# AdaLN block with gated long convolutions and capacity-limited expert routing

A Trainium2 kernel in raw Bass, and a series of changes to it. Each change is traced through the code, then its result is given.

The kernel runs one block over four rows of 1024 tokens: modulation and normalisation, a qkv projection, a long convolution through DFT matmuls, a per-head Toeplitz mix, an output projection, and an expert layer whose slots are assigned by a threshold search. PE does the matmuls and transposes into the eight banks of `ps`, ACT and DVE read PSUM back, Pool shares the SBUF arithmetic and does the gathers, and SP issues most of the loads. Most SBUF buffers are views of one `arena`, reused from stage to stage, and `stage_end` makes each engine drain, add one to `stage_done[k]` and wait for 5. Inside a stage, counting semaphores order producers and consumers across engines. On DVE, `Chain.link` gives an instruction an increment and waits for it, and `chain.loop` checks that each loop trip makes a fixed number of links.

## The inputs

The reference program's inputs, by name, type and shape:

~~~text
L0_attn_u: float32 [4, 1024, 256]
L0_attn_Wq: float32 [256, 256]
L0_attn_bq: float32 [256]
L0_attn_Wk: float32 [256, 256]
L0_attn_bk: float32 [256]
L0_attn_Wv: float32 [256, 256]
L0_attn_bv: float32 [256]
L0_attn_ssm_k_kernel: float32 [256, 512]
L0_attn_ssm_k_D: float32 [256]
L0_attn_ssm_kernel: float32 [32, 512]
L0_attn_D: float32 [32]
L0_attn_Wo: float32 [256, 256]
L0_attn_bo: float32 [256]
L0_ffn_Wr: float32 [256, 8]
L0_ffn_W1: float32 [8, 256, 1024]
L0_ffn_W2: float32 [8, 1024, 256]
L0_c: float32 [4, 256]
L0_wmod: float32 [256, 1536]
~~~

## The kernel

This version passes the check below. Parts that the changes do not touch are left out, as marked.

~~~python
from contextlib import ExitStack, contextmanager
import numpy as np
import concourse.bass as bass
from concourse import mybir
ALU = mybir.AluOpType
ACT = mybir.ActivationFunctionType
AX = mybir.AxisListType
F32 = mybir.dt.float32
I32 = mybir.dt.int32
U32 = mybir.dt.uint32
F32R = mybir.dt.float32r
P = 128
B, L, D = 4, 1024, 256
TB = L // P
TILES = B * TB
DC = D // P
NJ = 8
HEADS = D // NJ
TAPS = 512
HALF = TAPS
FREQS = 2 * HALF
JT = FREQS // P
JR = JT // 2
JP = JT // 2
CT = HALF // P
BY_PARITY = (*range(0, CT, 2), *range(1, CT, 2))
OFFS = TAPS // P + 1
TOEP = OFFS * P
PAD = P + TAPS + P
E, F, TOPK = 8, 1024, 2
TOKENS = B * L
CAP = -(-TOKENS * TOPK * 5 // (4 * E))
SLOTS = E * CAP
FC = F // P
GROUP = 256
GT = GROUP // P
GROUPS = CAP // GROUP
PAIRS = (E - 2) // 2
FIRST, PAIR, LAST = range(GROUPS), range(GROUPS, 3 * GROUPS), range(GROUPS, 2 * GROUPS)
PIECE = 512
PIECES = 2 * DC * F // PIECE
PASSES = ((0, 0), (0, 1), (1, 0))
ROUNDS = 5
BITS = 30
LOGIT_BANK = (6, 6, 4, 5)
MODS = 6
SA, CA, GA, SB, CB, GB = range(MODS)
EPS = 1e-5
BANK = 512
ARENA = 27648
SPLIT = 184
def constants():
# ... lines 53 to 60 left out
    return {
# ... lines 62 to 67 left out
        "digit_int": np.tile(np.append(4 ** np.arange(BITS // 2 - 1, -1, -1)[:, None] * np.arange(1, 4), [0, 0, 0]).astype(np.int32), (P, 1)),
        "digit_unit": np.tile((4.0 ** np.arange(BITS // 2 - 1, -1, -1)).astype(np.float32), (P, 1)),
        "expert_id": np.tile(np.arange(E, dtype=np.float32), (P, 1)),
# ... lines 71 to 73 left out
class Chain:
    def __init__(self, eng, sem):
        self.eng, self.sem, self.base, self.n = eng, sem, 0, 0
    def link(self, instruction):
        self.n += 1
        instruction.then_inc(self.sem, 1)
        self.eng.wait_ge(self.sem, self.base + self.n)
    @contextmanager
    def loop(self, times, per):
        start = self.base + self.n
        with self.eng.Fori(0, times) as i:
            self.base, self.n = i * per + start, 0
            yield i
            assert self.n == per, (self.n, per)
        self.base, self.n = start + times * per, 0
def adaln_block(nc, u, w_qkv, b_all, k_taps, kD, ssm, sD, w_out, Wr, W1, W2, cT, wmod, K, out):
    with ExitStack() as ctx:
        def sb(name, shape, dt=F32):
            return ctx.enter_context(nc.sbuf_tensor(name, shape, dt))
        def sem(name):
            return ctx.enter_context(nc.semaphore(name))
# ... lines 95 to 97 left out
        ps = ctx.enter_context(nc.psum_tensor("ps", [P, 8, BANK], F32))
        def parts(name, start, shape):
            size = int(np.prod(shape[1:]))
            return parts_at(name, (start, start + size), shape)
        def parts_at(name, starts, shape):
            return [nc.alloc_sbuf_tensor_at(f"{name}_{part}", shape, F32R, offset=arena_at + 4 * start)
                    for start, part in zip(starts, ("high", "low"))]
        def region(start, size):
            return arena[:, start:start + size]
# ... lines 107 to 123 left out
        bias = region(BI0, 1024)
        dft = region(FT, 2048).rearrange("p (c m) -> p c m", c=CT)
        idft = region(IT, 2048).rearrange("p (j t) -> p j t", j=JP)
        kk_spec = region(KK0, 2048).rearrange("p (j e) -> p j e", j=JT)
        parity_spec = region(WQ0, 4096).rearrange("p (j h e) -> p j h e", j=JT, h=2)
        spec = region(R1, 4096).rearrange("p (j h e) -> p j h e", j=JT, h=2)
        folded_prod = region(R2, 4096).rearrange("p (j h e) -> p j h e", j=JT, h=2)
        tmp = [region(T0 + 2048 * i, 2048).rearrange("p (j h e) -> p j h e", j=JR, h=2) for i in range(2)]
        k_stage = region(FT + 2048, 2048).rearrange("p (c e) -> p c e", c=TB)
        kv_buf = [region(R1 + 2048 * i, 2048).rearrange("p (t i j) -> p t i j", t=TILES, i=NJ) for i in range(2)]
        kv_parts = [parts(f"kv{i}", FT + 4096 * i, [P, 2048]) for i in range(2)]
        toep_raw = [region(WQ0 + TOEP * i, TOEP) for i in range(2)]
        toep_parts = [parts(f"toep{i}", start, [P, TOEP]) for i, start in enumerate((KK0, MA0))]
# ... lines 137 to 199 left out
        mod_dram = nc.dram_tensor("mod_scratch", [B, 4 * D], F32)
        ssm_dram = nc.dram_tensor("ssm_scratch", [HEADS, PAD], F32)
        xe_dram = nc.dram_tensor("xe_scratch", [SLOTS + TOKENS, D], F32)
        ye_dram = nc.dram_tensor("ye_scratch", [SLOTS, D], F32)
# ... lines 204 to 218 left out
            sem(n) for n in ("w_qkv_high", "w_qkv_low", "h_full_ready", "hT_low"))
        var_ready, std_ready, x_shift_ready, h_ready, hT_psum, hT_high, qkv_psum, qkv_ready = (
            sem(n) for n in ("var_ready", "std_ready", "x_shift_ready", "h_ready", "hT_psum", "hT_high", "qkv_psum",
                             "qkv_ready"))
        spec_psum, spec_ready, parity_used, conv_psum, conv_ready, k_turned = (
            sem(n) for n in ("spec_psum", "spec_ready", "parity_used", "conv_psum", "conv_ready", "k_turned"))
        fold_ready = [sem(f"fold_ready{parity}") for parity in range(2)]
        toep_in = [sem(f"toep_in{i}") for i in range(2)]
        toep_high, toep_low, kv_ready, kv_high, kv_low, mix_psum, mix_read, zero_set, xe_zeroed, mod_d_in = (
            sem(n) for n in ("toep_high", "toep_low", "kv_ready", "kv_high", "kv_low", "mix_psum", "mix_read", "zero_set", "xe_zeroed", "mod_d_in"))
        x_again_in = [sem(f"x_again_in{i}") for i in range(2)]
        wo_ready, x_ready, yT_psum, yT_ready, attn_psum, x2_ready, var2_ready, std2_ready = (
            sem(n) for n in ("wo_ready", "x_ready", "yT_psum", "yT_ready", "attn_psum", "x2_ready",
# ... lines 232 to 251 left out
        def rows_of(b, lo, hi):
            return tile_view[:, :, bass.ds(b, 1), lo:hi].rearrange("p t o n -> p t (o n)")
        def mod_of(table, b, m, shape):
            return table[:, bass.ds(b, 1), m, :].to_broadcast(shape)
        ALL = [P, TB, D]
        HALF_ROW = TB // 2
        u_tiles = u.rearrange("b (t p) d -> b p t d", p=P)
        out_tiles = out.rearrange("b (t p) d -> b p t d", p=P)
        def stage_end(eng, k):
            eng.drain().then_inc(stage_done[k], 1)
            eng.wait_ge(stage_done[k], 5)
        def backwards(v):
            last = v[:, v.shape[1] - 1:v.shape[1]]
            return bass.AP(last.tensor, last.offset, [last.ap[0], [-1, v.shape[1]]])
        kv_flat = [region(R1 + 2048 * i, 2048) for i in range(2)]
        def parity_tiles(v, parity):
            return v.rearrange("p (j o) h e -> p o j h e", o=2)[:, parity]
        kk_parity_view = kk_parity.rearrange("p (j h e) -> p j h e", j=JT, h=1)
        kk_view = kk_spec.unsqueeze(2)
        real, imag = slice(0, JR), slice(JR, JT)
        def join_parities(engine, dst, src, part, e):
            even, odd = (parity_tiles(src[:, part, :, e], o) for o in range(2))
            mid = part.start + JR // 2
            engine.tensor_tensor(dst[:, part.start:mid, :, e], even, odd, ALU.add)
            return engine.tensor_tensor(dst[:, mid:part.stop, :, e], even, odd, ALU.subtract)
        def spectral_product(eng, engine, link, b, e, width):
            eng.wait_ge(spec_ready, JT * b + JT + 4)
            join_parities(engine, spec, parity_spec, real, e)
            link(join_parities(engine, spec, parity_spec, imag, e))
            eng.sem_inc(parity_used, 1)
            for i, (to, source) in enumerate(((real, imag), (imag, real))):
                factor = sign[:, 1 - i:2 - i]
                if engine is nc.vector:
                    last = engine.scalar_tensor_tensor(spec[:, to, 1, e], spec[:, source, 0, e], factor, spec[:, to, 1, e],
                                                       ALU.mult, ALU.add)
                else:
                    last = engine.tensor_scalar(tmp[i][:, :, 0, e], spec[:, source, 0, e], factor, None, ALU.mult)
            link(last)
            if engine is nc.gpsimd:
                for i, to in enumerate((real, imag)):
                    last = engine.tensor_tensor(spec[:, to, 1, e], spec[:, to, 1, e], tmp[i][:, :, 0, e], ALU.add)
                link(last)
            shape = [P, JR, 2, width]
            k_re, k_im = (kk_view[:, part, :, e].to_broadcast(shape) for part in (real, imag))
            s_re, s_im, t0, t1 = spec[:, real, :, e], spec[:, imag, :, e], tmp[0][:, :, :, e], tmp[1][:, :, :, e]
            engine.tensor_tensor(t0, k_re, s_re, ALU.mult)
            link(engine.tensor_tensor(t1, k_im, s_im, ALU.mult))
            link(engine.tensor_tensor(t0, t0, t1, ALU.subtract))
            engine.tensor_tensor(t1, k_re, s_im, ALU.mult)
            link(engine.tensor_tensor(s_re, k_im, s_re, ALU.mult))
            link(engine.tensor_tensor(s_im, t1, s_re, ALU.add))
            for parity, op in enumerate((ALU.add, ALU.subtract)):
                if b >= 1:
                    eng.wait_ge(conv_psum, CT * (b - 1) + (parity + 1) * CT // 2)
                for part, v in enumerate((t0, s_im)):
                    j = parity * JP + part * JP // 2
                    last = engine.tensor_tensor(folded_prod[:, j:j + JP // 2, :, e], v[:, 0:JP // 2], v[:, JP // 2:JP], op)
                link(last)
                eng.sem_inc(fold_ready[parity], 1)
        def w_piece(q, part, piece):
            table = (w1_parts if piece < PIECES // 2 else w2_parts)[q][part]
            start = PIECE * (piece % (PIECES // 2))
            return table[:, start:start + PIECE].rearrange("p (s f) -> p s f", f=D)
        def raw_piece(q, piece):
            return w_raw[q][:, 2 * piece:2 * piece + 2]
        block = ctx.enter_context(nc.Block())
        @block.sync
        def _(sp):
# ... lines 320 to 322 left out
            sp.dma_start(x_buf[0], u_tiles[0]).then_inc(x_in[0], 16)
            sp.dma_start(ident[:], K["ident"]).then_inc(ident_in, 16)
            sp.dma_start(kkT.rearrange("p (c o) e -> p c (o e)", o=2),
                         k_taps.rearrange("(c p o) e -> p c (o e)", p=P, o=2)).then_inc(kk_in, 16)
            sp.dma_start(dft, K["dft"].rearrange("(c p) m -> p c m", p=P)).then_inc(dft_in, 16)
            sp.dma_start(x_buf[1], u_tiles[1]).then_inc(x_in[1], 16)
            sp.dma_start(wqkvT, w_qkv.rearrange("(c p) n -> p c n", p=P)).then_inc(w_qkv_in, 16)
            sp.dma_start(bias, b_all.to_broadcast([P, 4 * D])).then_inc(bias_in, 16)
            sp.wait_ge(ssm_ready, 2)
            sp.dma_start(ssm_dram[:, :], ssm_pad[0:HEADS, :]).then_inc(ssm_out, 16)
            sp.dma_start(idft, K["idft"].rearrange("(j p) t -> p j t", p=P)).then_inc(idft_in, 16)
            for dst, name in ((sign, "sign"), (group_ones, "group_ones"),
                              (group_before, "group_before"), (digit_int, "digit_int"),
                              (digit_unit, "digit_unit"), (expert_id, "expert_id"),
                              (slot_base, "slot_base"), (trash_slot, "trash_slot")):
                sp.dma_start(dst[:], K[name]).then_inc(consts_in, 16)
            sp.dma_start(wr_sb[:], Wr.rearrange("(c p) e -> p c e", p=P)).then_inc(consts_in, 16)
            for b in range(2, B):
                sp.wait_ge(hT_psum, 4 * (b - 1))
# ... lines 342 to 349 left out
            def load_toeplitz(h):
                shifted = bass.AP(ssm_dram, h * PAD, [[1, P], [1, TOEP]])
                sp.dma_start(toep_raw[h % 2], shifted).then_inc(toep_in[h % 2], 16)
            with sp.Fori(0, B) as b:
                for parity in range(2):
                    sp.wait_ge(conv_ready, CT * b + CT + (parity + 1) * CT // 2)
                    for half in range(2):
                        dst = tile_view[parity::2, half::2, bass.ds(b, 1), 2 * D:3 * D].rearrange("p t o n -> p t (o n)")
                        sp.dma_start(dst, k_stage[half * P // 2:(half + 1) * P // 2, parity::2]).then_inc(k_turned, 16)
            sp.wait_ge(parity_used, 2 * B + 2)
            load_toeplitz(0)
# ... lines 361 to 363 left out
            for h in range(HEADS):
# ... lines 365 to 367 left out
                if h == 1:
                    sp.dma_start(woT, w_out.rearrange("(c p) n -> p c n", p=P)).then_inc(wo_in, 16)
                    for b in range(B):
                        sp.dma_start(mod_d[:, b].rearrange("p m d -> p (m d)"),
                                     mod_dram[b:b + 1, :].to_broadcast([P, 4 * D])).then_inc(mod_d_in, 16)
                    sp.wait_ge(zero_set, 1)
                if 1 <= h <= 10:
# ... lines 375 to 388 left out
            def load_weights(e, q):
                for c in range(DC):
                    sp.dma_start(w_raw[q][:, 4 * c:4 * c + 4],
                                 w1_rows[bass.ds(e, 1), :, c].rearrange("o p s f -> (o p) s f")).then_inc(w_in[q], 16)
                sp.dma_start(w_raw[q][:, 8:16],
                             w2_rows[bass.ds(e, 1)].rearrange("o p c n -> (o p) c n")).then_inc(w_in[q], 16)
            def load_rows(n, s):
                sp.wait_ge(xeT_psum, n + 1)
                sp.dma_start(xe[s], xe_rows[bass.ds(n, 1)].rearrange("o p t d -> (o p) t d")).then_inc(xe_in[s], 16)
            def store_rows(n, s):
                sp.wait_ge(ye_ready, n + 1)
                sp.dma_start(ye_rows[bass.ds(n, 1)].rearrange("o p t d -> (o p) t d"), y_sb[s]).then_inc(ye_out[s], 16)
            def groups(pair, ks):
                for k in ks:
# ... lines 403 to 428 left out
        def _(pool):
# ... lines 430 to 469 left out
            def prepare_row(b):
                s = b % 2
                if b >= 2:
                    pool.wait_ge(x2_ready, b - 1)
                nc.gpsimd.tensor_tensor(wo_gated[s], woT, mod_d[:, b, 0:1, :].to_broadcast([P, DC, D]), ALU.mult).then_inc(wo_ready, 1)
                nc.gpsimd.tensor_tensor(bo_gated[s], bias[:, 3 * D:4 * D], mod_d[:, b, 0, :], ALU.mult).then_inc(wo_ready, 1)
                pool.wait_ge(wo_ready, 2 * b + 2)
                pool.wait_ge(x_again_in[s], 16 * (b // 2 + 1))
                nc.gpsimd.tensor_tensor(x_again[s], x_again[s], bo_gated[s].unsqueeze(1).to_broadcast(ALL), ALU.add).then_inc(x_ready, 1)
# ... lines 479 to 482 left out
            def shift_rows(b):
                pool.wait_ge(scaled2, b + 1)
                h2 = rows_of(b, 2 * D, 3 * D)
                nc.gpsimd.tensor_tensor(h2, h2, mod_d[:, b, 1:2, :].to_broadcast(ALL), ALU.add).then_inc(h2_ready, 1)
# ... lines 487 to 493 left out
            def weights_low(e, q, pieces):
                for piece in pieces:
                    pool.wait_ge(w_high, PIECES * e + piece + 1)
                    nc.gpsimd.tensor_tensor(w_piece(q, 1, piece), raw_piece(q, piece), w_piece(q, 0, piece).bitcast(F32),
                                            ALU.subtract).then_inc(w_low, 1)
# ... lines 499 to 513 left out
            def gather(r, tile, source, signal):
                nc.gpsimd.indirect_dma_start(
                    qkv[:, tile, 2 * D * (1 - r):2 * D * (1 - r) + D], None, source,
                    bass.IndirectOffsetOnAxis(ap=from_slot[r][:, tile:tile + 1], axis=0)).then_inc(signal, 16)
            def wait_stored(groups):
                for s in range(2):
                    pool.wait_ge(ye_out[s], 16 * ((groups + 1 - s) // 2 + 1))
# ... lines 521 to 539 left out
        def _(act):
            def copy(dst, src):
                return nc.scalar.activation(dst, src, ACT.Copy)
            act.wait_ge(c_in, 16)
            nc.scalar.activation(c_exp[:], c_sb[:], ACT.Exp, scale=-1.0).then_inc(exp_c, 1)
            act.wait_ge(eps_set, 1)
            def normalize_x(b):
# ... lines 547 to 554 left out
            def h_high(b):
                for g in range(4):
                    half, dc = g // 2, g % 2
                    act.wait_ge(h_full_ready, 4 * b + g + 1)
                    copy(hT_parts[b % 2][0][:, dc, half * BANK:(half + 1) * BANK], h_full[g % 2]).then_inc(hT_high, 1)
# ... lines 560 to 573 left out
            def spec_out(b):
                for j in range(JT):
                    act.wait_ge(spec_psum, JT * b + j + 1)
                    if j == 0:
                        act.wait_ge(parity_used, 2 * b + 2)
                    copy(parity_spec[:, j].rearrange("p h e -> p (h e)"), ps[:, j % 4]).then_inc(spec_ready, 1)
            def conv_out(b):
                for i, c in enumerate(BY_PARITY):
                    act.wait_ge(conv_psum, CT * b + i + 1)
                    if i == 0:
                        act.wait_ge(k_turned, 64 * b + 64)
                    copy(k_stage[:, c::CT], ps[:, 4 + c].rearrange("p (h e) -> p h e", h=2)).then_inc(conv_ready, 1)
            spec_out(0)
            spec_out(1)
# ... lines 588 to 604 left out
            def y_turned(b):
                for g in range(4):
                    act.wait_ge(yT_psum, 4 * b + g + 1)
                    copy(yT[:, g // 2, (g % 2) * BANK:(g % 2 + 1) * BANK], ps[:, 4 + g % 2]).then_inc(yT_ready, 1)
            def normalize(b):
                act.wait_ge(var2_ready, b + 1)
                nc.scalar.activation(std[:], mean_var[:, :, 1], ACT.Sqrt, bias=eps[:]).then_inc(std2_ready, 1)
                act.wait_ge(shift_ready, b + 1)
                for t in range(TB):
                    last = nc.scalar.activation(tile_view[:, t, b, 2 * D:3 * D], tile_view[:, t, b, D:2 * D], ACT.Identity,
                                                scale=std[:, t:t + 1], bias=shift[:, t:t + 1])
                last.then_inc(norm2_ready, 1)
            def h2_turned(b):
                for g in range(4):
                    dc = g // 2
                    act.wait_ge(h2T_psum, 4 * b + g + 1)
                    nc.scalar.activation(h2T[:, dc, (g % 2) * BANK:(g % 2 + 1) * BANK], ps[:, 6 + g % 2], ACT.Identity,
                                         scale=modT[:, 3, dc, b:b + 1], bias=modT[:, 1, dc, b:b + 1]).then_inc(h2T_ready, 1)
            def exponentials(b):
                act.wait_ge(centred, b + 1)
                of_row = [v.rearrange("p (t b) e -> p t b e", b=B)[:, :, b] for v in (probs, logits)]
                nc.scalar.activation(*of_row, ACT.Exp).then_inc(exp_done, 1)
            y_turned(0)
            y_turned(1)
            normalize(0)
            for b in range(B):
                h2_turned(b)
                if b + 2 < B:
                    y_turned(b + 2)
                if b + 1 < B:
                    normalize(b + 1)
                if b + 2 < B:
                    exponentials(b)
            for b in (B - 2, B - 1):
                exponentials(b)
            stage_end(act, 3)
            def weights_high(e, q, pieces):
                for piece in pieces:
                    copy(w_piece(q, 0, piece), raw_piece(q, piece)).then_inc(w_high, 1)
            for e in range(2):
                act.wait_ge(w_in[e], 48)
                weights_high(e, e, range(PIECES))
            stage_end(act, 4)
            def weight_rows(b):
                act.wait_ge(low_rows_in[b], 16 * TB)
                for t in range(TB):
                    tile = t * B + b
                    row = qkv[:, tile, 2 * D:3 * D]
                    last = nc.scalar.activation(row, row, ACT.Copy, scale=weight[0][:, tile:tile + 1])
                last.then_inc(weighted, 1)
# ... lines 655 to 678 left out
        def _(dve):
            chain = Chain(dve, chain_v)
            link = chain.link
            def tt(o, a, b_, op):
                return nc.vector.tensor_tensor(o, a, b_, op)
            def tile_stats(b, t):
                return nc.vector.bn_stats(stats[:, t, :], x_buf[b % 2][:, t, :])
            def row_stats(b):
                dve.wait_ge(x_in[b % 2], 16 * (b // 2 + 1))
                for t in range(TB):
                    last = tile_stats(b, t)
                link(last)
            def finish_stats(b):
                if b >= 1:
                    dve.wait_ge(h_ready, b)
                for t in range(TB):
                    last = nc.vector.bn_aggr(mean_var[:, t, :], stats[:, t, :])
                last.then_inc(var_ready, 1)
                dve.wait_ge(std_ready, b + 1)
                link(nc.vector.reciprocal(std[:], std[:]))
                dve.wait_ge(var_ready, b + 1)
                nc.vector.scalar_tensor_tensor(shift[:], mean_var[:, :, 0], -1.0, std[:], ALU.mult, ALU.mult).then_inc(x_shift_ready, 1)
                dve.wait_ge(x_shift_ready, b + 1)
            def h_rows(b):
                for g in range(4):
                    dc = g % 2
                    dve.wait_ge(hT_psum, 4 * b + g + 1)
                    if 4 * b + g >= 2:
                        dve.wait_ge(hT_low, 4 * b + g - 1)
                    nc.vector.tensor_scalar(h_full[g % 2], ps[:, g], modT[:, 2, dc, b:b + 1], modT[:, 0, dc, b:b + 1],
                                            ALU.mult, ALU.add).then_inc(h_full_ready, 1)
            def clamp(m):
                v = mod_row[0:B, m * D:(m + 1) * D]
                link(nc.vector.tensor_scalar(clamp_b[0:B, :], v, -1.0, None, ALU.mult))
                nc.vector.tensor_scalar(clamp_a[0:B, :], v, 0.0, 2.0, ALU.is_ge, ALU.mult)
                link(tt(clamp_b[0:B, :], clamp_b[0:B, :], v, ALU.max))
                nc.vector.tensor_scalar_max(clamp_b[0:B, :], clamp_b[0:B, :], 0.25)
                link(nc.vector.tensor_scalar_add(clamp_a[0:B, :], clamp_a[0:B, :], -1.0))
                link(tt(v, clamp_a[0:B, :], clamp_b[0:B, :], ALU.mult))
# ... lines 718 to 742 left out
                dve.sem_inc(ye_out[s], 16)
            nc.vector.memset(eps[:], EPS).then_inc(eps_set, 1)
            dve.wait_ge(exp_c, 1)
            link(nc.vector.tensor_scalar_add(c_exp[:], c_exp[:], 1.0))
            link(nc.vector.reciprocal(c_exp[:], c_exp[:]))
            tt(siluT[:], c_sb[:], c_exp[:], ALU.mult).then_inc(siluT_ready, 1)
            row_stats(0)
            finish_stats(0)
            dve.wait_ge(modT_psum, 1)
            nc.vector.tensor_copy(modT[:, 0:2], modT_ps[:, 0:2]).then_inc(modT_ready, 1)
            nc.vector.tensor_scalar_add(modT[:, 2:4], modT_ps[:, 2:4], 1.0).then_inc(modT_ready, 1)
            dve.wait_ge(mod_psum, 2)
            nc.vector.tensor_copy(mod_row[0:B, :], ps[0:B, 1:3].rearrange("p a n -> p (a n)")).then_inc(mod_read, 1)
            dve.wait_ge(mod_read, 1)
            row_stats(1)
            h_rows(0)
            finish_stats(1)
            v = mod_row[0:B, 2 * D:3 * D]
            link(nc.vector.tensor_scalar_add(v, v, 1.0))
            dve.wait_ge(bias_in, 16)
            for b in range(B):
                qkv_out(b)
                if b + 2 < B:
# ... lines 766 to 775 left out
            def products(h, s):
                for g in range(4):
                    tiles = slice(8 * g, 8 * g + 8)
                    k_i = qkv[:, tiles, bass.ds(h * NJ + 2 * D, NJ)].unsqueeze(3).to_broadcast([P, 8, NJ, NJ])
                    v_j = qkv[:, tiles, bass.ds(h * NJ + D, NJ)].unsqueeze(2).to_broadcast([P, 8, NJ, NJ])
                    tt(kv_buf[s][:, tiles], k_i, v_j, ALU.mult).then_inc(kv_ready, 1)
            def gate_and_sum(h, s):
                for g in range(4):
                    tiles = slice(8 * g, 8 * g + 8)
                    q_i = qkv[:, tiles, bass.ds(h * NJ, NJ)].unsqueeze(3).to_broadcast([P, 8, NJ, NJ])
                    dve.wait_ge(mix_psum, 4 * h + g + 6)
                    tt(qy[g], ps[:, 4 * s + g].rearrange("p (t i j) -> p t i j", t=8, i=NJ), q_i,
                       ALU.mult).then_inc(mix_read, 1)
                    dve.wait_ge(mix_read, 4 * h + g + 1 + 8)
                    dve.sem_inc(waited, 1)
                    nc.vector.tensor_reduce(qkv[:, tiles, bass.ds(h * NJ, NJ)],
                                            qy[g].rearrange("p t i j -> p t j i"), AX.X, ALU.add)
# ... lines 793 to 801 left out
            def residual(b):
                dve.wait_ge(attn_psum, b + 1)
                dve.wait_ge(x_ready, b + 1)
                att = ps[:, 0:4].rearrange("p a n -> p (a n)").rearrange("p (t d) -> p t d", t=TB)
                tt(rows_of(b, D, 2 * D), att, x_again[b % 2], ALU.add).then_inc(x2_ready, 1)
                dve.wait_ge(x2_ready, b + 1)
                if b >= 1:
# ... lines 809 to 820 left out
            def scale_rows(b):
                dve.wait_ge(h2T_psum, 4 * b + 4)
                h2 = rows_of(b, 2 * D, 3 * D)
                tt(h2, h2, mod_d[:, b, 2:3, :].to_broadcast(ALL), ALU.mult).then_inc(scaled2, 1)
            def of_row(v, b):
                return v.rearrange("p (t b) e -> p t b e", b=B)[:, :, b] if len(v.shape) == 3 else v.rearrange("p (t b) -> p t b", b=B)[:, :, b]
            ROW = [P, TB, E]
            def centre_logits(b):
                row, greatest = of_row(logits, b), of_row(row_max, b)
                dve.wait_ge(logit_psum, b + 1)
                nc.vector.tensor_copy(row, ps[:, LOGIT_BANK[b], 0:TB * E].rearrange("p (t e) -> p t e", t=TB)).then_inc(logit_ready, 1)
                dve.wait_ge(logit_ready, b + 1)
                link(nc.vector.tensor_reduce(greatest, row, AX.X, ALU.max))
                tt(row, row, greatest.unsqueeze(2).to_broadcast(ROW), ALU.subtract).then_inc(centred, 1)
            def choose_experts(b):
                prob, total, lower = of_row(probs, b), of_row(row_sum, b), of_row(row_max, b)
                dve.wait_ge(exp_done, b + 1)
                link(nc.vector.tensor_reduce(total, prob, AX.X, ALU.add))
                link(nc.vector.reciprocal(total, total))
# ... lines 840 to 862 left out
                for r in range(2):
                    last = tt(gate_cols[:, r, :, b].rearrange("p e q -> p q e"), gate[:, r::2], mark[:, r::2], ALU.add)
                last.then_inc(gate_ready, 1)
            dve.wait_ge(mod_d_in, 16 * B)
            residual(0)
# ... lines 868 to 876 left out
            choose_experts(B - 1)
            stage_end(dve, 3)
            dve.wait_ge(gateT_psum, 1)
            nc.vector.memset(theta[:], 0)
            nc.vector.memset(ones_l, 1.0)
            link(nc.vector.tensor_copy(gate_l, ps[:, 0, 0:256]))
            nc.vector.memset(accepted[:], 0)
            link(nc.vector.tensor_copy(base[:], digit_int[:, 0:3]))
            with chain.loop(BITS // 2 // ROUNDS, 4 * ROUNDS) as turn:
                for i in range(ROUNDS):
                    n = turn * ROUNDS + i
                    link(tt(cand[:], base[:], accepted[:].to_broadcast([P, 3]), ALU.bitwise_or))
                    for d in range(3):
                        last = nc.vector.tensor_scalar(junk[d], gate_l, cand[:, d:d + 1].bitcast(F32), None, ALU.is_ge, ALU.add,
                                                       accum_out=count[:, d:d + 1])
                    last.then_inc(count_ready, 1)
                    link(tt(theta[:], theta[:], accepted[:], ALU.bitwise_or))
                    tt(base[:], theta[:].to_broadcast([P, 3]), digit_int[:, bass.ds(n * 3 + 3, 3)], ALU.bitwise_or)
                    dve.wait_ge(count_psum, n + 1)
                    link(nc.vector.tensor_scalar(reached[:], ps[:, 1, 0:3], float(CAP), None, ALU.is_ge, ALU.add, accum_out=digit[:]))
                    link(nc.vector.tensor_scalar(accepted[:], digit[:], digit_unit[:, bass.ds(n, 1)], None, ALU.mult))
            link(tt(theta[:], theta[:], accepted[:], ALU.bitwise_or))
            th = theta[:].bitcast(F32)
            nc.vector.tensor_scalar(is_gt, gate_l, th, None, ALU.is_gt, ALU.add,
                                    accum_out=count[:, 0:1]).then_inc(count_ready, 1)
            link(nc.vector.tensor_scalar(is_eq, gate_l, th, None, ALU.is_equal, ALU.add, accum_out=row_total[:]))
            dve.wait_ge(count_psum, BITS // 2 + 1)
            link(nc.vector.tensor_scalar(need[:], ps[:, 1, 0:1], -1.0, float(CAP), ALU.mult, ALU.add))
# ... lines 905 to 919 left out
                src = ps[:, 2, par * P:(par + 1) * P].rearrange("p (e b q) -> p q b e", e=E, b=B)
                last = nc.vector.tensor_copy(dst, src)
            link(last)
            for r, mask in enumerate((first, second)):
                link(tt(picked, slot_t, mask, ALU.mult))
                link(nc.vector.tensor_reduce(slot[r], picked, AX.X, ALU.add))
                link(nc.vector.scalar_tensor_tensor(slot_tmp, slot[r], 0.5, trash_slot[:], ALU.is_lt, ALU.mult))
                link(tt(slot_tmp, slot_tmp, slot[r], ALU.add))
                nc.vector.tensor_scalar_add(to_slot[r][:], slot_tmp, -1.0).then_inc(to_slot_ready, 1)
                dve.wait_ge(to_slot_ready, r + 1)
            for r in range(2):
                nc.vector.scalar_tensor_tensor(weight[r][:], slot[r], 0.5, weight[r][:], ALU.is_ge, ALU.mult)
                last = nc.vector.tensor_scalar(from_slot[r][:], slot[r], -1.0, 0.0, ALU.add, ALU.max)
            link(last)
            stage_end(dve, 4)
            def add_low_rows(b):
                dve.wait_ge(weighted, b + 1)
                rows, x2 = rows_of(b, 2 * D, 3 * D), rows_of(b, D, 2 * D)
                link(tt(rows, rows, mod_of(mod_d, b, 3, ALL), ALU.mult))
                link(tt(x2, x2, rows, ALU.add))
            def groups(pair, ks):
                for k in ks:
                    n = pair * 2 * GROUPS + k
                    for a in range(4):
                        dve.wait_ge(hid_high, 4 * n + a + 1)
                        part = slice(512 * a, 512 * a + 512)
                        nc.vector.scalar_tensor_tensor(hid_parts[1][:, part], ps[:, a], 0.0, hid_parts[0][:, part].bitcast(F32),
                                                       ALU.max, ALU.subtract).then_inc(hid_low, 1)
                    if ks is not LAST or k < 2 * GROUPS - 1:
                        dve.wait_ge(xeT_high, n + 2)
                        tt(xeT_parts[1][:], ps[:, 6], xeT_parts[0][:].bitcast(F32), ALU.subtract).then_inc(xeT_low, 1)
                    dve.wait_ge(ye_psum, n + 2)
                    dve.wait_ge(ye_out[k % 2], (pair * GROUPS + k // 2 + 1) * 16)
# ... lines 953 to 956 left out
            dve.wait_ge(xeT_high, 1)
            tt(xeT_parts[1][:], ps[:, 6], xeT_parts[0][:].bitcast(F32), ALU.subtract).then_inc(xeT_low, 1)
            groups(0, FIRST)
            with dve.Fori(0, PAIRS) as pair:
                groups(pair, PAIR)
            groups(PAIRS, LAST)
            for b in range(B):
                for half in range(2):
# ... lines 965 to 972 left out
                    rows = tile_view[:, tiles, b, 0:D]
                    tt(rows, rows, tile_view[:, tiles, b, D:2 * D], ALU.add).then_inc(out_ready, 1)
        @block.tensor
        def _(pe):
# ... lines 977 to 990 left out
            def h_transposes(b):
                pe.wait_ge(h_ready, b + 1)
                for g in range(4):
                    half, dc = g // 2, g % 2
                    if b >= 1:
                        pe.wait_ge(h_full_ready, 4 * (b - 1) + g + 1)
                    for t in range(4):
                        last = transpose(ps[:, g, t * P:(t + 1) * P],
                                         x_buf[b % 2][:, half * 4 + t, dc * P:(dc + 1) * P], ident[:])
                    last.then_inc(hT_psum, 1)
            def qkv_products(b, half):
                pe.wait_ge(hT_low, 4 * b + 2 * half + 2)
                for tb in range(half * TB // 2, (half + 1) * TB // 2):
                    bank = 4 + 2 * (tb % 2)
                    if b >= 1 or tb >= 2:
                        pe.wait_ge(qkv_ready, TB * b + tb - 1)
                    elif b == 0:
                        pe.wait_ge(kk_copied, tb + 1)
                    in_order = slice(tb * P, (tb + 1) * P)
                    every_other = slice(tb // 2 * 2 * P + tb % 2, tb // 2 * 2 * P + 2 * P, 2)
                    for lo, hi, times in ((0, 512, in_order), (512, 768, every_other)):
                        for dc in range(DC):
                            for i, (a, x) in enumerate(PASSES):
                                last = mm(ps[:, bank + lo // BANK, 0:hi - lo], hT_parts[b % 2][a][:, dc, times],
                                          wqkv_parts[dc][x][:, lo:hi], start=dc == 0 and i == 0, stop=dc == DC - 1 and i == 2)
                    last.then_inc(qkv_psum, 1)
            pe.wait_ge(dft_in, 16)
            pe.wait_ge(kkT_ready, 1)
            for j in range(JP):
                for parity in range(2):
                    for c in range(parity, CT, 2):
                        last = mm(ps[:, 4 + j, parity * D:(parity + 1) * D], dft[:, c, j * P:(j + 1) * P], kkT[:, c, :],
                                  start=c == parity, stop=c == CT - 2 + parity)
                if j % 2:
                    last.then_inc(kk_spec_psum, 1)
            pe.wait_ge(ident_in, 16)
            pe.wait_ge(modT_ready, 2)
            pe.wait_ge(mod_read, 1)
            h_transposes(0)
            pe.wait_ge(w_qkv_low, 2)
            for b in range(B):
                qkv_products(b, 0)
                if b + 1 < B:
                    h_transposes(b + 1)
                qkv_products(b, 1)
            stage_end(pe, 0)
            pe.wait_ge(idft_in, 16)
            def forward(b, groups=range(JT)):
                for n in groups:
                    j, parity = n // 2, n % 2
                    pe.wait_ge(spec_ready, JT * b + n + 1)
                    for c in range(parity, CT, 2):
                        halves = tile_view[:, c::CT, bass.ds(b, 1), 2 * D:3 * D].rearrange("p h o n -> p h (o n)")
                        last = mm(ps[:, n % 4].rearrange("p (h e) -> p h e", h=2), dft[:, c, j * P:(j + 1) * P], halves,
                                  start=c == parity, stop=c == CT - 2 + parity)
                    last.then_inc(spec_psum, 1)
            def inverse(b):
                for i, c in enumerate(BY_PARITY):
                    if i % 2 == 0:
                        pe.wait_ge(fold_ready[i // 2], 2 * b + 2)
                    pe.wait_ge(conv_ready, CT * b + i + 1)
                    for j in range(JP):
                        last = mm(ps[:, 4 + c], idft[:, j, c * P:(c + 1) * P], folded_prod[:, c % 2 * JP + j].rearrange("p h e -> p (h e)"),
                                  start=j == 0, stop=j == JP - 1)
                    last.then_inc(conv_psum, 1)
            forward(0)
            forward(1)
            forward(2, range(JT // 2))
            inverse(0)
# ... lines 1060 to 1094 left out
            def attention_out(b):
                pe.wait_ge(yT_ready, 4 * b + 4)
                pe.wait_ge(wo_ready, 2 * b + 1)
                if b >= 1:
                    pe.wait_ge(x2_ready, b)
                for tb in range(TB):
                    for cc in range(DC):
                        last = mm(ps[:, tb // 2, (tb % 2) * D:(tb % 2 + 1) * D], yT[:, cc, tb * P:(tb + 1) * P],
                                  wo_gated[b % 2][:, cc, :], start=cc == 0, stop=cc == DC - 1)
                last.then_inc(attn_psum, 1)
            def h2_transposes(b):
                pe.wait_ge(norm2_ready, b + 1)
                if 1 <= b < B - 1:
                    pe.wait_ge(logit_ready, b)
                for g in range(4):
                    if g >= 2:
                        pe.wait_ge(h2T_ready, 4 * b + g - 1)
                    for t in range(4):
                        tb = (g % 2) * 4 + t
                        last = transpose(ps[:, 6 + g % 2, t * P:(t + 1) * P],
                                         tile_view[:, tb, b, 2 * D + (g // 2) * P:2 * D + (g // 2 + 1) * P], ident[:])
                    last.then_inc(h2T_psum, 1)
            def router(b):
                pe.wait_ge(h2T_ready, 4 * b + 4)
                for tb in range(TB):
                    for cc in range(DC):
                        last = mm(ps[:, LOGIT_BANK[b], tb * E:(tb + 1) * E], h2T[:, cc, tb * P:(tb + 1) * P], wr_sb[:, cc, :],
                                  start=cc == 0, stop=cc == DC - 1)
                last.then_inc(logit_psum, 1)
            for b in range(2):
                y_transposes(b)
                attention_out(b)
            for b in range(B):
                h2_transposes(b)
                if b + 2 < B:
                    y_transposes(b + 2)
                router(b)
                if b + 2 < B:
                    attention_out(b + 2)
            stage_end(pe, 3)
            pe.wait_ge(gate_ready, B)
            for par in range(2):
                cols = gate_cols[:, par].rearrange("p e b q -> p (e b q)")
                last = transpose(ps[:, 0, par * P:(par + 1) * P], cols, ident[:])
            last.then_inc(gateT_psum, 1)
            with pe.Fori(0, BITS // 2) as i:
                pe.wait_ge(count_ready, i + 1)
                mm(ps[:, 1, 0:3], group_ones[:], count[:], start=True, stop=True).then_inc(count_psum, 1)
            pe.wait_ge(count_ready, BITS // 2 + 1)
            mm(ps[:, 1, 0:1], group_ones[:], count[:, 0:1], start=True, stop=True).then_inc(count_psum, 1)
            for n in (2, 3):
                pe.wait_ge(count_ready, BITS // 2 + n)
                mm(ps[:, 1, 0:1], group_before[:], row_total[:], start=True, stop=True).then_inc(count_psum, 1)
            pe.wait_ge(slots_ready, 1)
            for par in range(2):
# ... lines 1150 to 1152 left out
            def transpose_rows(count, s):
                pe.wait_ge(xe_in[s], 16 * count)
                for dc in range(DC):
                    for t in range(GT):
                        last = transpose(ps[:, 6, dc * GROUP + t * P:dc * GROUP + (t + 1) * P],
                                         xe[s][:, t, dc * P:(dc + 1) * P], ident[:])
                last.then_inc(xeT_psum, 1)
# ... lines 1160 to 1192 left out
def kernel(**inputs):
# ... lines 1194 to 1215 left out
    for name, a in laid_out.items():
        a = np.ascontiguousarray(a)
        arrays[f"in_{name}"] = a
        args.append(nc.dram_tensor(f"in_{name}", a.shape, mybir.dt.from_np(a.dtype), kind="ExternalInput").ap())
    for name, a in constants().items():
        arrays[f"const_{name}"] = a
        tables[name] = nc.dram_tensor(f"const_{name}", a.shape, mybir.dt.from_np(a.dtype), kind="ExternalInput").ap()
    out = nc.dram_tensor("out", [B, L, D], F32, kind="ExternalOutput").ap()
# ... lines 1224 to 1227 left out
~~~

## The check

Each version is built for the chip and then run in the instruction-level simulator with its race detector on. The run must end, and the outputs must be finite and agree with the reference within bounds. A version can fail by a data race (a PSUM bank conflict among them), a semaphore race, a deadlock, NaN or inf, wrong values, a read of memory that it has not written, or a refusal by the build. The simulator fills memory that was never written with NaN and refuses most reads of bytes that still belong to an earlier tile.

## Change 1, to the kernel above

This one passes the check and is taken as given; a later change starts from it.

~~~diff
--- before.py
+++ after.py
@@ -127,7 +127,8 @@
         kk_spec = region(KK0, 2048).rearrange("p (j e) -> p j e", j=JT)
         parity_spec = region(WQ0, 4096).rearrange("p (j h e) -> p j h e", j=JT, h=2)
         spec = region(R1, 4096).rearrange("p (j h e) -> p j h e", j=JT, h=2)
-        folded_prod = region(R2, 4096).rearrange("p (j h e) -> p j h e", j=JT, h=2)
+        folded_even, folded_odd_0, folded_odd_1 = (region(start, 2048).rearrange("p (j h e) -> p j h e", j=JP, h=2)
+                                                   for start in (R2, R2 + 2048, IT + 2048))
         tmp = [region(T0 + 2048 * i, 2048).rearrange("p (j h e) -> p j h e", j=JR, h=2) for i in range(2)]
         k_stage = region(FT + 2048, 2048).rearrange("p (c e) -> p c e", c=TB)
         kv_buf = [region(R1 + 2048 * i, 2048).rearrange("p (t i j) -> p t i j", t=TILES, i=NJ) for i in range(2)]
@@ -222,7 +223,7 @@
                              "qkv_ready"))
         spec_psum, spec_ready, parity_used, conv_psum, conv_ready, k_turned = (
             sem(n) for n in ("spec_psum", "spec_ready", "parity_used", "conv_psum", "conv_ready", "k_turned"))
-        fold_ready = [sem(f"fold_ready{parity}") for parity in range(2)]
+        fold_ready = [[sem(f"fold_ready{parity}_{who}") for who in ("dve", "pool")] for parity in range(2)]
         toep_in = [sem(f"toep_in{i}") for i in range(2)]
         toep_high, toep_low, kv_ready, kv_high, kv_low, mix_psum, mix_read, zero_set, xe_zeroed, mod_d_in = (
             sem(n) for n in ("toep_high", "toep_low", "kv_ready", "kv_high", "kv_low", "mix_psum", "mix_read", "zero_set", "xe_zeroed", "mod_d_in"))
@@ -274,6 +275,8 @@
             mid = part.start + JR // 2
             engine.tensor_tensor(dst[:, part.start:mid, :, e], even, odd, ALU.add)
             return engine.tensor_tensor(dst[:, mid:part.stop, :, e], even, odd, ALU.subtract)
+        def folded(b, parity):
+            return (folded_odd_0, folded_odd_1)[b % 2] if parity else folded_even
         def spectral_product(eng, engine, link, b, e, width):
             eng.wait_ge(spec_ready, JT * b + JT + 4)
             join_parities(engine, spec, parity_spec, real, e)
@@ -301,13 +304,13 @@
             link(engine.tensor_tensor(s_re, k_im, s_re, ALU.mult))
             link(engine.tensor_tensor(s_im, t1, s_re, ALU.add))
             for parity, op in enumerate((ALU.add, ALU.subtract)):
-                if b >= 1:
-                    eng.wait_ge(conv_psum, CT * (b - 1) + (parity + 1) * CT // 2)
+                if b >= 1 and parity == 0:
+                    eng.wait_ge(conv_psum, CT * (b - 1) + CT // 2)
                 for part, v in enumerate((t0, s_im)):
-                    j = parity * JP + part * JP // 2
-                    last = engine.tensor_tensor(folded_prod[:, j:j + JP // 2, :, e], v[:, 0:JP // 2], v[:, JP // 2:JP], op)
+                    j = part * JP // 2
+                    last = engine.tensor_tensor(folded(b, parity)[:, j:j + JP // 2, :, e], v[:, 0:JP // 2], v[:, JP // 2:JP], op)
                 link(last)
-                eng.sem_inc(fold_ready[parity], 1)
+                eng.sem_inc(fold_ready[parity][engine is nc.gpsimd], 1)
         def w_piece(q, part, piece):
             table = (w1_parts if piece < PIECES // 2 else w2_parts)[q][part]
             start = PIECE * (piece % (PIECES // 2))
@@ -880,22 +883,18 @@
             nc.vector.memset(theta[:], 0)
             nc.vector.memset(ones_l, 1.0)
             link(nc.vector.tensor_copy(gate_l, ps[:, 0, 0:256]))
-            nc.vector.memset(accepted[:], 0)
-            link(nc.vector.tensor_copy(base[:], digit_int[:, 0:3]))
             with chain.loop(BITS // 2 // ROUNDS, 4 * ROUNDS) as turn:
                 for i in range(ROUNDS):
                     n = turn * ROUNDS + i
-                    link(tt(cand[:], base[:], accepted[:].to_broadcast([P, 3]), ALU.bitwise_or))
+                    link(tt(cand[:], theta[:].to_broadcast([P, 3]), digit_int[:, bass.ds(n * 3, 3)], ALU.bitwise_or))
                     for d in range(3):
                         last = nc.vector.tensor_scalar(junk[d], gate_l, cand[:, d:d + 1].bitcast(F32), None, ALU.is_ge, ALU.add,
                                                        accum_out=count[:, d:d + 1])
                     last.then_inc(count_ready, 1)
-                    link(tt(theta[:], theta[:], accepted[:], ALU.bitwise_or))
-                    tt(base[:], theta[:].to_broadcast([P, 3]), digit_int[:, bass.ds(n * 3 + 3, 3)], ALU.bitwise_or)
                     dve.wait_ge(count_psum, n + 1)
                     link(nc.vector.tensor_scalar(reached[:], ps[:, 1, 0:3], float(CAP), None, ALU.is_ge, ALU.add, accum_out=digit[:]))
                     link(nc.vector.tensor_scalar(accepted[:], digit[:], digit_unit[:, bass.ds(n, 1)], None, ALU.mult))
-            link(tt(theta[:], theta[:], accepted[:], ALU.bitwise_or))
+                    link(tt(theta[:], theta[:], accepted[:], ALU.bitwise_or))
             th = theta[:].bitcast(F32)
             nc.vector.tensor_scalar(is_gt, gate_l, th, None, ALU.is_gt, ALU.add,
                                     accum_out=count[:, 0:1]).then_inc(count_ready, 1)
@@ -1047,10 +1046,11 @@
             def inverse(b):
                 for i, c in enumerate(BY_PARITY):
                     if i % 2 == 0:
-                        pe.wait_ge(fold_ready[i // 2], 2 * b + 2)
+                        for who in range(2):
+                            pe.wait_ge(fold_ready[i // 2][who], b + 1)
                     pe.wait_ge(conv_ready, CT * b + i + 1)
                     for j in range(JP):
-                        last = mm(ps[:, 4 + c], idft[:, j, c * P:(c + 1) * P], folded_prod[:, c % 2 * JP + j].rearrange("p h e -> p (h e)"),
+                        last = mm(ps[:, 4 + c], idft[:, j, c * P:(c + 1) * P], folded(b, c % 2)[:, j].rearrange("p h e -> p (h e)"),
                                   start=j == 0, stop=j == JP - 1)
                     last.then_inc(conv_psum, 1)
             forward(0)
~~~

## Change 2, to the kernel above

~~~diff
--- before.py
+++ after.py
@@ -633,11 +633,9 @@
                     y_turned(b + 2)
                 if b + 1 < B:
                     normalize(b + 1)
-                if b + 2 < B:
-                    exponentials(b)
-            for b in (B - 2, B - 1):
-                exponentials(b)
             stage_end(act, 3)
+            act.wait_ge(centred, 1)
+            nc.scalar.activation(probs, logits, ACT.Exp).then_inc(exp_done, 1)
             def weights_high(e, q, pieces):
                 for piece in pieces:
                     copy(w_piece(q, 0, piece), raw_piece(q, piece)).then_inc(w_high, 1)
@@ -746,17 +744,20 @@
             link(nc.vector.tensor_scalar_add(c_exp[:], c_exp[:], 1.0))
             link(nc.vector.reciprocal(c_exp[:], c_exp[:]))
             tt(siluT[:], c_sb[:], c_exp[:], ALU.mult).then_inc(siluT_ready, 1)
-            row_stats(0)
-            finish_stats(0)
             dve.wait_ge(modT_psum, 1)
             nc.vector.tensor_copy(modT[:, 0:2], modT_ps[:, 0:2]).then_inc(modT_ready, 1)
             nc.vector.tensor_scalar_add(modT[:, 2:4], modT_ps[:, 2:4], 1.0).then_inc(modT_ready, 1)
+            row_stats(0)
+            finish_stats(0)
+            dve.wait_ge(kk_in, 16)
+            dve.wait_ge(kD_in, 16)
+            tt(kkT[0:1, 0, :], kkT[0:1, 0, :], kD_row[0:1, :], ALU.add).then_inc(kkT_ready, 1)
             dve.wait_ge(mod_psum, 2)
             nc.vector.tensor_copy(mod_row[0:B, :], ps[0:B, 1:3].rearrange("p a n -> p (a n)")).then_inc(mod_read, 1)
             dve.wait_ge(mod_read, 1)
             row_stats(1)
+            finish_stats(1)
             h_rows(0)
-            finish_stats(1)
             v = mod_row[0:B, 2 * D:3 * D]
             link(nc.vector.tensor_scalar_add(v, v, 1.0))
             dve.wait_ge(bias_in, 16)
~~~

The change replaces the per-row `exponentials` with one activation after `stage_end(act, 3)`, moves `finish_stats` and `modT` work, and adds a `kkT` update on the vector engine. Two things are to be checked: whether `kD_row` enters `kkT` exactly once before `kkT_ready` releases its readers, and whether every `exp_done` wait in `choose_experts` can be met before `stage_done[3]` must fill.

The diff adds on DVE an add of `kD_row[0:1, :]` into `kkT[0:1, 0, :]` with `.then_inc(kkT_ready, 1)`, and deletes no line that raises `kkT_ready`. The kernel above already gets past `pe.wait_ge(kkT_ready, 1)`, so an add with its increment stands outside the diff. DVE's start-up, as printed there, holds no such add before `h_rows(0)`, which waits for `hT_psum`, raised by PE only behind that wait. The older add is therefore another engine's, and of those only Pool sums two SBUF rows elementwise.

The new add waits for `kk_in` and `kD_in`, which count loads and say nothing of Pool's add. Two read-modify-writes of the same 256 columns run unordered: DVE can read the row while Pool writes it. Even in sequence `kD_row` would enter twice.

`choose_experts(0)` waits for `exp_done` 1. ACT raises it only after `stage_end(act, 3)`, which needs 5 in `stage_done[3]`, and DVE's share comes after `choose_experts(B - 1)`. That circle is a second fault, stages later, so the race on `kkT` is met first.

Verdict: it fails with a data race.

Result: the version failed with a data race.

~~~text
RaceCondition: Single-core race (core 0)
READ(arena) without proper synchronization with prior op WRITE(arena) which is Pool instruction #11, but this READ is only synchronized with Pool instructions through #5.
Prior Instruction I-489 :  PL TensorTensor wait:S[kD_in]>=16 out=[dt.float32@arena_set+23552:[[27648, 1], [1, 256]]] in=[dt.float32@arena_set+23552:[[27648, 1], [1, 256]], dt.float32@arena_set+22272:[[27648, 1], [1, 256]]] op=AluOpType.add  update:S[kkT_ready]++1
Current Instruction I-2107 : DVE TensorTensor wait:S[kD_in]>=16 out=[dt.float32@arena_set+23552:[[27648, 1], [1, 256]]] in=[dt.float32@arena_set+23552:[[27648, 1], [1, 256]], dt.float32@arena_set+22272:[[27648, 1], [1, 256]]] op=AluOpType.add  update:S[kkT_ready]++1
~~~

## Change 3, to the kernel above

~~~diff
--- before.py
+++ after.py
@@ -1023,9 +1023,6 @@
                                   start=c == parity, stop=c == CT - 2 + parity)
                 if j % 2:
                     last.then_inc(kk_spec_psum, 1)
-            pe.wait_ge(ident_in, 16)
-            pe.wait_ge(modT_ready, 2)
-            pe.wait_ge(mod_read, 1)
             h_transposes(0)
             pe.wait_ge(w_qkv_low, 2)
             for b in range(B):
@@ -1104,7 +1101,7 @@
                 last.then_inc(attn_psum, 1)
             def h2_transposes(b):
                 pe.wait_ge(norm2_ready, b + 1)
-                if 1 <= b < B - 1:
+                if b >= 1:
                     pe.wait_ge(logit_ready, b)
                 for g in range(4):
                     if g >= 2:
@@ -1118,7 +1115,7 @@
                 pe.wait_ge(h2T_ready, 4 * b + 4)
                 for tb in range(TB):
                     for cc in range(DC):
-                        last = mm(ps[:, LOGIT_BANK[b], tb * E:(tb + 1) * E], h2T[:, cc, tb * P:(tb + 1) * P], wr_sb[:, cc, :],
+                        last = mm(ps[:, 6, tb * E:(tb + 1) * E], h2T[:, cc, tb * P:(tb + 1) * P], wr_sb[:, cc, :],
                                   start=cc == 0, stop=cc == DC - 1)
                 last.then_inc(logit_psum, 1)
             for b in range(2):
@@ -1132,7 +1129,7 @@
                 if b + 2 < B:
                     attention_out(b + 2)
             stage_end(pe, 3)
-            pe.wait_ge(gate_ready, B)
+            pe.wait_ge(gate_ready, 1)
             for par in range(2):
                 cols = gate_cols[:, par].rearrange("p e b q -> p (e b q)")
                 last = transpose(ps[:, 0, par * P:(par + 1) * P], cols, ident[:])
~~~

The change removes three tensor-engine waits before `h_transposes(0)`, puts all router logits in bank 6 with a `logit_ready` wait for every later row, and lowers the `gate_ready` threshold to 1. Two things are to be checked: whether the vector engine's reads of `modT_ps` and of banks 1 and 2 precede `h_transposes(0)`, and whether each row's bank 6 logits are copied before reuse.

DVE first runs `finish_stats(0)`, which ends by raising `x_shift_ready` and waiting for it. Only then does it read `modT_ps` twice, each with `.then_inc(modT_ready, 1)`, and copy `ps[0:B, 1:3]`. `ps` has shape `[P, 8, BANK]` and fills PSUM, so `modT_ps` is a view of it. The tap matmuls take banks `4 + j`, 4 to 7, and the copy takes 1 and 2, which leaves bank 0 or 3.

`h_transposes(0)` writes `ps[:, g]` for g = 0 to 3. Its own wait is `h_ready` 1, which reports normalised rows; those need the statistics of `finish_stats(0)`, not the reads behind them. PE can write the bank while DVE reads `modT_ps`. The Trainium skill, "PSUM — Partial Sum Buffer", says that two engines on one bank and quadrant collide without arbitration.

In `router`, rows 0 to 3 now land in bank 6, and the `logit_ready` wait precedes each reuse. `centre_logits` still reads `LOGIT_BANK[b]`, banks 4 and 5 for rows 2 and 3: another fault. It lies beyond `stage_end(pe, 0)`, so the bank conflict comes first.

Verdict: it fails with a data race.

Result: the version failed with a data race.

~~~text
PsumBankConflict: PSUM bank conflict (core 0): PE WRITE(ps) and the earlier DVE READ(ps) both use PSUM bank 0, partitions 0-31, and nothing orders them: the earlier instruction is DVE instruction #24 and engine PE is only synchronized with DVE instructions through #22. Two engines may not access one 2048-byte PSUM bank within the same 32-partition quadrant at the same time, reads included and whether or not their bytes overlap (here partitions 0-127 on DVE and 0-127 on PE): the bank is one single-ported RAM per partition and the hardware does not arbitrate. On trn2 the NEFF runs to completion and NRT reports TRAINIUM_NC_ERROR_TYPE_PSUM_COLLISION (NRT_EXEC_COMPLETED_WITH_ERR, code 1004), a colliding read can return corrupted data and a colliding Activation or DVE write is mostly dropped; measured for every pairing of a PE write, an Activation read or write and a DVE read or write in one block, clean across quadrants and across banks. Order the two with a semaphore wait, or put them on different banks. (neuron-cc's scheduler fences such pairs, in a pass concourse does not run; Tile serializes the accesses to each PSUM bank.)
[cut]
~~~

## Change 4, on top of change 1

~~~diff
--- before.py
+++ after.py
@@ -883,18 +883,22 @@
             nc.vector.memset(theta[:], 0)
             nc.vector.memset(ones_l, 1.0)
             link(nc.vector.tensor_copy(gate_l, ps[:, 0, 0:256]))
+            nc.vector.memset(accepted[:], 0)
+            link(nc.vector.tensor_copy(base[:], digit_int[:, 0:3]))
             with chain.loop(BITS // 2 // ROUNDS, 4 * ROUNDS) as turn:
                 for i in range(ROUNDS):
                     n = turn * ROUNDS + i
-                    link(tt(cand[:], theta[:].to_broadcast([P, 3]), digit_int[:, bass.ds(n * 3, 3)], ALU.bitwise_or))
+                    link(tt(cand[:], base[:], accepted[:].to_broadcast([P, 3]), ALU.bitwise_or))
                     for d in range(3):
                         last = nc.vector.tensor_scalar(junk[d], gate_l, cand[:, d:d + 1].bitcast(F32), None, ALU.is_ge, ALU.add,
                                                        accum_out=count[:, d:d + 1])
                     last.then_inc(count_ready, 1)
+                    link(tt(theta[:], theta[:], accepted[:], ALU.bitwise_or))
+                    tt(base[:], theta[:].to_broadcast([P, 3]), digit_int[:, bass.ds(n * 3 + 3, 3)], ALU.bitwise_or)
                     dve.wait_ge(count_psum, n + 1)
                     link(nc.vector.tensor_scalar(reached[:], ps[:, 1, 0:3], float(CAP), None, ALU.is_ge, ALU.add, accum_out=digit[:]))
                     link(nc.vector.tensor_scalar(accepted[:], digit[:], digit_unit[:, bass.ds(n, 1)], None, ALU.mult))
-                    link(tt(theta[:], theta[:], accepted[:], ALU.bitwise_or))
+            link(tt(theta[:], theta[:], accepted[:], ALU.bitwise_or))
             th = theta[:].bitcast(F32)
             nc.vector.tensor_scalar(is_gt, gate_l, th, None, ALU.is_gt, ALU.add,
                                     accum_out=count[:, 0:1]).then_inc(count_ready, 1)
~~~

The change restores the digit search that precomputes `base` and ORs in `accepted` when forming `cand`, with `theta` updated one round later and once more after the loop. Two things are to be checked: whether `base` and `accepted` together give every round's `cand` all digits accepted so far, and whether each round makes the four links that `chain.loop` counts while the `digit_int` slice stays in range.

Rounds run n = 0 to 14, three trips of `ROUNDS` = 5. Before them `accepted` is 0 and `base` is `digit_int[:, 0:3]`, so round 0 tries the three multiples of 4^14. In round n, `theta` takes in digit n-1 from `accepted`, `base` becomes `theta` with the columns of round n+1, and `accepted` then receives digit n. The next `cand` joins digits 0 to n-1 from `base`, digit n from `accepted` and its own candidates; each digit has its own two bits, so the OR loses nothing. The OR after the loop puts digit 14 into `theta` before `th` is used.

`base` carries no link, but the linked `reached` and `accepted` instructions follow it on DVE's in-order queue and are waited for before `cand` reads it.

Each round links `cand`, `theta`, `reached` and `accepted`: 4, or 20 per trip, equal to `4 * ROUNDS`. The table has 15 * 3 + 3 = 48 columns, and the slice at `n * 3 + 3` ends at 48 for n = 14, on the appended zeros.

Verdict: it passes the check.

Result: the version passed the check.

## Change 5, on top of change 4

~~~diff
--- before.py
+++ after.py
@@ -223,7 +223,7 @@
                              "qkv_ready"))
         spec_psum, spec_ready, parity_used, conv_psum, conv_ready, k_turned = (
             sem(n) for n in ("spec_psum", "spec_ready", "parity_used", "conv_psum", "conv_ready", "k_turned"))
-        fold_ready = [[sem(f"fold_ready{parity}_{who}") for who in ("dve", "pool")] for parity in range(2)]
+        fold_ready = [sem(f"fold_ready{parity}") for parity in range(2)]
         toep_in = [sem(f"toep_in{i}") for i in range(2)]
         toep_high, toep_low, kv_ready, kv_high, kv_low, mix_psum, mix_read, zero_set, xe_zeroed, mod_d_in = (
             sem(n) for n in ("toep_high", "toep_low", "kv_ready", "kv_high", "kv_low", "mix_psum", "mix_read", "zero_set", "xe_zeroed", "mod_d_in"))
@@ -310,7 +310,7 @@
                     j = part * JP // 2
                     last = engine.tensor_tensor(folded(b, parity)[:, j:j + JP // 2, :, e], v[:, 0:JP // 2], v[:, JP // 2:JP], op)
                 link(last)
-                eng.sem_inc(fold_ready[parity][engine is nc.gpsimd], 1)
+                eng.sem_inc(fold_ready[parity], 1)
         def w_piece(q, part, piece):
             table = (w1_parts if piece < PIECES // 2 else w2_parts)[q][part]
             start = PIECE * (piece % (PIECES // 2))
@@ -1050,8 +1050,7 @@
             def inverse(b):
                 for i, c in enumerate(BY_PARITY):
                     if i % 2 == 0:
-                        for who in range(2):
-                            pe.wait_ge(fold_ready[i // 2][who], b + 1)
+                        pe.wait_ge(fold_ready[i // 2], 2 * b + 2)
                     pe.wait_ge(conv_ready, CT * b + i + 1)
                     for j in range(JP):
                         last = mm(ps[:, 4 + c], idft[:, j, c * P:(c + 1) * P], folded(b, c % 2)[:, j].rearrange("p h e -> p (h e)"),
~~~

The change merges the per-engine `fold_ready` semaphores into one per parity, for which `inverse` waits at `2 * b + 2`, while the odd buffers still alternate by row. Two things are to be checked: whether `fold_ready[1]` at that count proves that both engines have written row `b`'s odd half, and whether `fold_ready[0]` at that count proves the same for `folded_even`.

DVE and Pool each add one to `fold_ready[1]` per row, and `inverse(0)` waits there for 2. As in the version it starts from, only the even half waits for PE: `if b >= 1 and parity == 0:`, with a `conv_psum` threshold of 2 for row 1. PE reaches that count after columns c = 0 and 2 of `inverse(0)`, before its wait on `fold_ready[1]`. Pool then folds row 1's even half, writes `folded_odd_1` without a further wait and adds its second one.

Row 1's `spec_ready` wait does not hold Pool back. The ACT copies behind it need `parity_used`, which `spectral_product` raises after the joins, before either half is folded. With DVE still in row 0's odd half, Pool's 1 + 1 makes 2. PE's wait passes and its matmuls read columns of `folded_odd_0` that DVE has not written.

For `fold_ready[0]`, row 1's increments lie behind `conv_psum` 2, which PE raises only after passing its own wait for 2. There the count does mean both engines, so `folded_even` is safe; the odd semaphore is not.

Verdict: it fails with a semaphore race.

Result: the version failed with a semaphore race.

~~~text
SemaphoreRace: Pool (I-592) increments semaphore 159:fold_ready1 from 2 to 3 and is not ordered after PE (I-4453)'s wait for it >= 2, which can be met by DVE (I-2355) (incremented it to 2) and also by this update: on hardware the wait may pass after either.
~~~

## Change 6, to the kernel above

~~~diff
--- before.py
+++ after.py
@@ -885,17 +885,15 @@
             with chain.loop(BITS // 2 // ROUNDS, 4 * ROUNDS) as turn:
                 for i in range(ROUNDS):
                     n = turn * ROUNDS + i
-                    link(tt(cand[:], base[:], accepted[:].to_broadcast([P, 3]), ALU.bitwise_or))
+                    link(tt(cand[:], theta[:].to_broadcast([P, 3]), digit_int[:, bass.ds(n * 3, 3)], ALU.bitwise_or))
                     for d in range(3):
                         last = nc.vector.tensor_scalar(junk[d], gate_l, cand[:, d:d + 1].bitcast(F32), None, ALU.is_ge, ALU.add,
                                                        accum_out=count[:, d:d + 1])
                     last.then_inc(count_ready, 1)
-                    link(tt(theta[:], theta[:], accepted[:], ALU.bitwise_or))
-                    tt(base[:], theta[:].to_broadcast([P, 3]), digit_int[:, bass.ds(n * 3 + 3, 3)], ALU.bitwise_or)
                     dve.wait_ge(count_psum, n + 1)
                     link(nc.vector.tensor_scalar(reached[:], ps[:, 1, 0:3], float(CAP), None, ALU.is_ge, ALU.add, accum_out=digit[:]))
                     link(nc.vector.tensor_scalar(accepted[:], digit[:], digit_unit[:, bass.ds(n, 1)], None, ALU.mult))
-            link(tt(theta[:], theta[:], accepted[:], ALU.bitwise_or))
+                    link(tt(theta[:], theta[:], accepted[:], ALU.bitwise_or))
             th = theta[:].bitcast(F32)
             nc.vector.tensor_scalar(is_gt, gate_l, th, None, ALU.is_gt, ALU.add,
                                     accum_out=count[:, 0:1]).then_inc(count_ready, 1)
~~~

The change forms `cand` directly from `theta` and the current `digit_int` columns, and moves the `theta` update from after the count to the end of each digit round. Two things are to be checked: whether `theta` holds every accepted digit before the next `cand` and the final comparisons read it, and whether each round still makes the four links that `chain.loop` counts.

`theta` is set to 0 before the loop, and the linked copies of `gate_l` and `base` follow on DVE's in-order queue and are waited for, so round 0 reads zeros. Round n forms `cand` from `theta` and `digit_int[:, bass.ds(n * 3, 3)]`, the three multiples of 4^(14-n). After `count_psum` reaches n + 1, `reached` sums to the digit, `accepted` becomes that digit times 4^(14-n), and a linked OR puts it into `theta`. The link is waited for before the next `cand`. After round 14 the same link stands ahead of `th`, so the `is_gt` and `is_eq` comparisons read all 15 digits. The slice ends at column 45 of 48.

The links in a round are `cand`, `reached`, `accepted` and `theta`: 4. Five rounds make 20, which is the `4 * ROUNDS` that `assert self.n == per` checks, over three trips. After them `chain.loop` sets `self.base` to `start + times * per`, so the link that stood behind the loop can go: its increment goes with its wait, and later links count on from there. `count_ready` still rises once per round, as PE's loop expects.

Verdict: it passes the check.

Result: the version passed the check.
